# Moving the copy of the transposed row maxima from the vector engine to the scalar engine, and merging the two copies of the weighted sums

A Trainium2 kernel in raw Bass, reviewed for correctness before it was run.

## The reference

~~~python
import numpy as np
import jax
import jax.numpy as jnp
def _softmax(x, axis=-1):
    return jax.nn.softmax(x, axis=axis)
def _gelu(x):
    return jax.nn.gelu(x, approximate=True)
def _silu(x):
    return jax.nn.silu(x)
def _sigmoid(x):
    return jax.nn.sigmoid(x)
def _layernorm(x, axis=-1, eps=1e-05):
    m = jnp.mean(x, axis=axis, keepdims=True)
    v = jnp.var(x, axis=axis, keepdims=True)
    return (x - m) / jnp.sqrt(v + eps)
def _scatter_add(tgt, idx, src, axis=0):
    return tgt.at[idx].add(src)
def _segment_sum(src, seg, n):
    return jax.ops.segment_sum(src, seg, n)
kernel_name = 'mk_cond_seq_d2_seqx_r8_a44a9b'
def setup_inputs(seed: int=0):
    np.random.seed(seed)
    _w = jnp.asarray
    def _rec_inputs():
        import jax
        import jax.numpy as jnp
        _rk = jax.random.key(seed)
        x = 7.22e-05 + 1 * jax.random.normal(jax.random.fold_in(_rk, 1), (16, 128, 128), jnp.float32)
        _lenS = 128 - jax.random.randint(jax.random.fold_in(_rk, 7), (16,), 0, max(1, 128 // 4) + 1, jnp.int32)
        _lenS2 = 128 - jax.random.randint(jax.random.fold_in(_rk, 8), (16,), 0, max(1, 128 // 4) + 1, jnp.int32)
        cond_1024 = 0.0061147 + 1.02565 * jax.random.normal(jax.random.fold_in(_rk, 11), (16, 128), jnp.float32)
        _validS = jnp.arange(128)[None, :] < _lenS[:, None]
        _validS2 = jnp.arange(128)[None, :] < _lenS2[:, None]
        _causal = jnp.tril(jnp.ones((128, 128), dtype=bool))
        mask_BxS_bk1 = jnp.broadcast_to(_validS[:, :], (16, 128))
        return (x, cond_1024, mask_BxS_bk1)
    x, cond_1024, mask_BxS_bk1 = _rec_inputs()
    def _L0_cond_setup():
        import jax, jax.numpy as jnp
        import numpy as np
        DIM = 128
        MLP_RATIO = 4
        EPS = 1e-06
        def rmsnorm(x, w):
            return x * jax.lax.rsqrt(jnp.mean(x * x, axis=-1, keepdims=True) + EPS) * w
        def film(x, cond, w, b):
            ss = cond @ w + b
            scale, shift = jnp.split(ss, 2, axis=-1)
            return x * (1.0 + scale[:, None, :]) + shift[:, None, :]
        key = jax.random.key(seed)
        ks = jax.random.split(key, 16)
        B, N, D = (4, 256, DIM)
        H = D * MLP_RATIO
        s = lambda fan_in: 1.0 / np.sqrt(fan_in)
        return {'x': jax.random.normal(ks[0], (B, N, D), jnp.float32), 'cond': jax.random.normal(ks[1], (B, D), jnp.float32), 'norm1_w': jnp.ones((D,), jnp.float32), 'film1_w': jax.random.normal(ks[2], (D, 2 * D), jnp.float32) * s(D), 'film1_b': jnp.zeros((2 * D,), jnp.float32), 'q_w': jax.random.normal(ks[3], (D, D), jnp.float32) * s(D), 'q_b': jnp.zeros((D,), jnp.float32), 'k_w': jax.random.normal(ks[4], (D, D), jnp.float32) * s(D), 'k_b': jnp.zeros((D,), jnp.float32), 'v_w': jax.random.normal(ks[5], (D, D), jnp.float32) * s(D), 'v_b': jnp.zeros((D,), jnp.float32), 'proj_w': jax.random.normal(ks[6], (D, D), jnp.float32) * s(D), 'proj_b': jnp.zeros((D,), jnp.float32), 'norm2_w': jnp.ones((D,), jnp.float32), 'film2_w': jax.random.normal(ks[7], (D, 2 * D), jnp.float32) * s(D), 'film2_b': jnp.zeros((2 * D,), jnp.float32), 'mlp_w1': jax.random.normal(ks[8], (D, H), jnp.float32) * s(D), 'mlp_b1': jnp.zeros((H,), jnp.float32), 'mlp_w2': jax.random.normal(ks[9], (H, D), jnp.float32) * s(H), 'mlp_b2': jnp.zeros((D,), jnp.float32)}
    _L0_cond_all = _L0_cond_setup()
    _L0_cond_in = {k: v for k, v in _L0_cond_all.items() if k in ('norm1_w', 'film1_w', 'film1_b', 'q_w', 'q_b', 'k_w', 'k_b', 'v_w', 'v_b', 'proj_w', 'proj_b', 'norm2_w', 'film2_w', 'film2_b', 'mlp_w1', 'mlp_b1', 'mlp_w2', 'mlp_b2')}
    del _L0_cond_all
    def _L1_cond_setup():
        import jax, jax.numpy as jnp
        import numpy as np
        B, N, C = (8, 128, 128)
        H = 16
        HD = C // H
        MLP = 4 * C
        EPS = 1e-06
        def _layernorm(x):
            mu = jnp.mean(x, axis=-1, keepdims=True)
            var = jnp.mean((x - mu) ** 2, axis=-1, keepdims=True)
            return (x - mu) * jax.lax.rsqrt(var + EPS)
        def _modulate(x, shift, scale):
            return x * (1.0 + scale[:, None, :]) + shift[:, None, :]
        def _attention(x, padding_mask, qkv_w, qkv_b, proj_w, proj_b):
            b, n, cdim = x.shape
            qkv = x @ qkv_w.T + qkv_b
            qkv = qkv.reshape(b, n, 3, H, HD).transpose(2, 0, 3, 1, 4)
            q, k, v = (qkv[0], qkv[1], qkv[2])
            scale = HD ** (-0.5)
            attn = jnp.einsum('bhnd,bhmd->bhnm', q, k) * scale
            mask = padding_mask[:, None, :] & padding_mask[:, :, None]
            attn = jnp.where(mask[:, None, :, :], attn, -1000000000.0)
            attn = jax.nn.softmax(attn, axis=-1)
            out = jnp.einsum('bhnm,bhmd->bhnd', attn, v)
            out = out.transpose(0, 2, 1, 3).reshape(b, n, cdim)
            return out @ proj_w.T + proj_b
        key = jax.random.key(seed)
        ks = jax.random.split(key, 12)
        x = jax.random.normal(ks[0], (B, N, C), dtype=jnp.float32)
        c = jax.random.normal(ks[1], (B, C), dtype=jnp.float32)
        lengths = jax.random.randint(ks[2], (B,), N // 2, N + 1)
        padding_mask = jnp.arange(N)[None, :] < lengths[:, None]
        s = 0.02
        qkv_w = jax.random.normal(ks[3], (3 * C, C), dtype=jnp.float32) * s
        qkv_b = jnp.zeros((3 * C,), dtype=jnp.float32)
        proj_w = jax.random.normal(ks[4], (C, C), dtype=jnp.float32) * s
        proj_b = jnp.zeros((C,), dtype=jnp.float32)
        fc1_w = jax.random.normal(ks[5], (MLP, C), dtype=jnp.float32) * s
        fc1_b = jnp.zeros((MLP,), dtype=jnp.float32)
        fc2_w = jax.random.normal(ks[6], (C, MLP), dtype=jnp.float32) * s
        fc2_b = jnp.zeros((C,), dtype=jnp.float32)
        ada_w = jax.random.normal(ks[7], (6 * C, C), dtype=jnp.float32) * s
        ada_b = jnp.zeros((6 * C,), dtype=jnp.float32)
        return {'x': x, 'c': c, 'padding_mask': padding_mask, 'qkv_w': qkv_w, 'qkv_b': qkv_b, 'proj_w': proj_w, 'proj_b': proj_b, 'fc1_w': fc1_w, 'fc1_b': fc1_b, 'fc2_w': fc2_w, 'fc2_b': fc2_b, 'ada_w': ada_w, 'ada_b': ada_b}
    _L1_cond_all = _L1_cond_setup()
    _L1_cond_in = {k: v for k, v in _L1_cond_all.items() if k in ('qkv_w', 'qkv_b', 'proj_w', 'proj_b', 'fc1_w', 'fc1_b', 'fc2_w', 'fc2_b', 'ada_w', 'ada_b')}
    del _L1_cond_all
    return {'x': x, 'cond_1024': cond_1024, 'mask_BxS_bk1': mask_BxS_bk1, 'L0_cond_norm1_w': _L0_cond_in['norm1_w'], 'L0_cond_film1_w': _L0_cond_in['film1_w'], 'L0_cond_film1_b': _L0_cond_in['film1_b'], 'L0_cond_q_w': _L0_cond_in['q_w'], 'L0_cond_q_b': _L0_cond_in['q_b'], 'L0_cond_k_w': _L0_cond_in['k_w'], 'L0_cond_k_b': _L0_cond_in['k_b'], 'L0_cond_v_w': _L0_cond_in['v_w'], 'L0_cond_v_b': _L0_cond_in['v_b'], 'L0_cond_proj_w': _L0_cond_in['proj_w'], 'L0_cond_proj_b': _L0_cond_in['proj_b'], 'L0_cond_norm2_w': _L0_cond_in['norm2_w'], 'L0_cond_film2_w': _L0_cond_in['film2_w'], 'L0_cond_film2_b': _L0_cond_in['film2_b'], 'L0_cond_mlp_w1': _L0_cond_in['mlp_w1'], 'L0_cond_mlp_b1': _L0_cond_in['mlp_b1'], 'L0_cond_mlp_w2': _L0_cond_in['mlp_w2'], 'L0_cond_mlp_b2': _L0_cond_in['mlp_b2'], 'L1_cond_qkv_w': _L1_cond_in['qkv_w'], 'L1_cond_qkv_b': _L1_cond_in['qkv_b'], 'L1_cond_proj_w': _L1_cond_in['proj_w'], 'L1_cond_proj_b': _L1_cond_in['proj_b'], 'L1_cond_fc1_w': _L1_cond_in['fc1_w'], 'L1_cond_fc1_b': _L1_cond_in['fc1_b'], 'L1_cond_fc2_w': _L1_cond_in['fc2_w'], 'L1_cond_fc2_b': _L1_cond_in['fc2_b'], 'L1_cond_ada_w': _L1_cond_in['ada_w'], 'L1_cond_ada_b': _L1_cond_in['ada_b']}
def reference(x, cond_1024, mask_BxS_bk1, L0_cond_norm1_w, L0_cond_film1_w, L0_cond_film1_b, L0_cond_q_w, L0_cond_q_b, L0_cond_k_w, L0_cond_k_b, L0_cond_v_w, L0_cond_v_b, L0_cond_proj_w, L0_cond_proj_b, L0_cond_norm2_w, L0_cond_film2_w, L0_cond_film2_b, L0_cond_mlp_w1, L0_cond_mlp_b1, L0_cond_mlp_w2, L0_cond_mlp_b2, L1_cond_qkv_w, L1_cond_qkv_b, L1_cond_proj_w, L1_cond_proj_b, L1_cond_fc1_w, L1_cond_fc1_b, L1_cond_fc2_w, L1_cond_fc2_b, L1_cond_ada_w, L1_cond_ada_b):
    import jax
    import jax.numpy as jnp
    def _L0_cond_ref(x, cond, norm1_w, film1_w, film1_b, q_w, q_b, k_w, k_b, v_w, v_b, proj_w, proj_b, norm2_w, film2_w, film2_b, mlp_w1, mlp_b1, mlp_w2, mlp_b2):
        import jax, jax.numpy as jnp
        import numpy as np
        DIM = 128
        MLP_RATIO = 4
        EPS = 1e-06
        def rmsnorm(x, w):
            return x * jax.lax.rsqrt(jnp.mean(x * x, axis=-1, keepdims=True) + EPS) * w
        def film(x, cond, w, b):
            ss = cond @ w + b
            scale, shift = jnp.split(ss, 2, axis=-1)
            return x * (1.0 + scale[:, None, :]) + shift[:, None, :]
        B, N, D = x.shape
        x_in = x
        h = film(rmsnorm(x, norm1_w), cond, film1_w, film1_b)
        Q = h @ q_w + q_b
        K = h @ k_w + k_b
        V = h @ v_w + v_b
        scores = jnp.einsum('bnd,bmd->bnm', Q, K) * D ** (-0.5)
        attn = jax.nn.softmax(scores, axis=-1)
        out = jnp.einsum('bnm,bmd->bnd', attn, V)
        x = x_in + (out @ proj_w + proj_b)
        x_in = x
        h = film(rmsnorm(x, norm2_w), cond, film2_w, film2_b)
        h = jax.nn.gelu(h @ mlp_w1 + mlp_b1, approximate=False) @ mlp_w2 + mlp_b2
        return x_in + h
    def _L1_cond_ref(x, c, padding_mask, qkv_w, qkv_b, proj_w, proj_b, fc1_w, fc1_b, fc2_w, fc2_b, ada_w, ada_b):
        import jax, jax.numpy as jnp
        import numpy as np
        B, N, C = (8, 128, 128)
        H = 16
        HD = C // H
        MLP = 4 * C
        EPS = 1e-06
        def _layernorm(x):
            mu = jnp.mean(x, axis=-1, keepdims=True)
            var = jnp.mean((x - mu) ** 2, axis=-1, keepdims=True)
            return (x - mu) * jax.lax.rsqrt(var + EPS)
        def _modulate(x, shift, scale):
            return x * (1.0 + scale[:, None, :]) + shift[:, None, :]
        def _attention(x, padding_mask, qkv_w, qkv_b, proj_w, proj_b):
            b, n, cdim = x.shape
            qkv = x @ qkv_w.T + qkv_b
            qkv = qkv.reshape(b, n, 3, H, HD).transpose(2, 0, 3, 1, 4)
            q, k, v = (qkv[0], qkv[1], qkv[2])
            scale = HD ** (-0.5)
            attn = jnp.einsum('bhnd,bhmd->bhnm', q, k) * scale
            mask = padding_mask[:, None, :] & padding_mask[:, :, None]
            attn = jnp.where(mask[:, None, :, :], attn, -1000000000.0)
            attn = jax.nn.softmax(attn, axis=-1)
            out = jnp.einsum('bhnm,bhmd->bhnd', attn, v)
            out = out.transpose(0, 2, 1, 3).reshape(b, n, cdim)
            return out @ proj_w.T + proj_b
        mod = jax.nn.silu(c) @ ada_w.T + ada_b
        shift_msa, scale_msa, gate_msa, shift_mlp, scale_mlp, gate_mlp = jnp.split(mod, 6, axis=1)
        h = _modulate(_layernorm(x), shift_msa, scale_msa)
        x = x + gate_msa[:, None, :] * _attention(h, padding_mask, qkv_w, qkv_b, proj_w, proj_b)
        h = _modulate(_layernorm(x), shift_mlp, scale_mlp)
        h = jax.nn.gelu(h @ fc1_w.T + fc1_b, approximate=True) @ fc2_w.T + fc2_b
        x = x + gate_mlp[:, None, :] * h
        return x
    x = _L0_cond_ref(x, cond_1024, L0_cond_norm1_w, L0_cond_film1_w, L0_cond_film1_b, L0_cond_q_w, L0_cond_q_b, L0_cond_k_w, L0_cond_k_b, L0_cond_v_w, L0_cond_v_b, L0_cond_proj_w, L0_cond_proj_b, L0_cond_norm2_w, L0_cond_film2_w, L0_cond_film2_b, L0_cond_mlp_w1, L0_cond_mlp_b1, L0_cond_mlp_w2, L0_cond_mlp_b2)
    x = _L1_cond_ref(x, cond_1024, mask_BxS_bk1, L1_cond_qkv_w, L1_cond_qkv_b, L1_cond_proj_w, L1_cond_proj_b, L1_cond_fc1_w, L1_cond_fc1_b, L1_cond_fc2_w, L1_cond_fc2_b, L1_cond_ada_w, L1_cond_ada_b)
    return x
_drawn_inputs = setup_inputs
def setup_inputs(seed=0):
    import zlib
    import numpy as np
    out = dict(_drawn_inputs(seed))
    spreads = {'L0_cond_norm1_w': (1.0, 0.2),
     'L0_cond_film1_b': (0.0, 0.1),
     'L0_cond_q_b': (0.0, 0.1),
     'L0_cond_k_b': (0.0, 0.8),
     'L0_cond_v_b': (0.0, 0.1),
     'L0_cond_proj_b': (0.0, 0.1),
     'L0_cond_norm2_w': (1.0, 0.2),
     'L0_cond_film2_b': (0.0, 0.1),
     'L0_cond_mlp_b1': (0.0, 0.1),
     'L0_cond_mlp_b2': (0.0, 0.1),
     'L1_cond_qkv_b': (0.0, 0.8),
     'L1_cond_proj_b': (0.0, 0.8),
     'L1_cond_fc1_b': (0.0, 0.8),
     'L1_cond_fc2_b': (0.0, 0.8),
     'L1_cond_ada_b': (0.0, 0.8)}
    factors = {'L1_cond_qkv_w': 8.0,
     'L1_cond_proj_w': 8.0,
     'L1_cond_fc1_w': 8.0,
     'L1_cond_fc2_w': 8.0,
     'L1_cond_ada_w': 5.363}
    for name, (base, spread) in spreads.items():
        noise = np.random.default_rng([zlib.crc32(name.encode()), seed]).standard_normal(out[name].shape)
        drawn = base * np.exp(spread * noise) if base else spread * noise
        out[name] = jnp.asarray(drawn.astype(out[name].dtype))
    for name, factor in factors.items():
        out[name] = (out[name] * factor).astype(out[name].dtype)
    return out
~~~

## The kernel before

This version passed the check below.

Parts that the change does not touch are left out, as marked.

~~~python
from contextlib import ExitStack
import concourse.bass as bass
from concourse import mybir
F32 = mybir.dt.float32
F32R = mybir.dt.float32r
BF16 = mybir.dt.bfloat16
I32 = mybir.dt.int32
ALU = mybir.AluOpType
ACT = mybir.ActivationFunctionType
AX = mybir.AxisListType
B, N, C = 16, 128, 128
H, HD = 16, 8
F = 4 * C
FC = F // C
G = 4
EPS = 1e-6
MASKED = -1e9
MASK_ROW, MAX_ROW = 1, 2
TILE, STEP = 32, 4
LEAD = 7
S_BANK = (0, 1, 0, 4)
T_BANK = (2, 5, 2, 3)
UP_BANK = (5, 2, 3, 0, 1) + (4, 2, 3, 0, 1) * 3
DOWN_BANK = (5, 7)
_W = [("cond", B), ("film1", 2 * C), ("cols0", 16), ("film2", 2 * C), ("qt", C), ("kt", C), ("vt", C),
# ... lines 26 to 31 left out
W_ALL = _n
_R = [("proj_b", C), ("mlp_b2", C), ("proj1_b", C), ("fc2_b", C), ("gate_b", 2 * C)]
# ... lines 34 to 37 left out
R_ALL = _n
def build(nc, x, weights, rows, mask, gates, out):
    with ExitStack() as ctx:
        def sb(name, shape, dt=F32):
            return ctx.enter_context(nc.sbuf_tensor(name, shape, dt))
        def sem(name):
            return ctx.enter_context(nc.semaphore(name))
        W = sb("W", [128, W_ALL])
        R = sb("R", [128, R_ALL])
# ... lines 47 to 94 left out
        aug_rows = nc.dram_tensor("aug_rows", (3, B, N), F32, kind="Internal").ap()
# ... lines 96 to 102 left out
        nm = [sb(f"nm{u}", [N, 16]) for u in range(2)]
        nmT = [sb(f"nmT{u}", [16, N]) for u in range(2)]
        pT = [shared[:, 4 * u:4 * u + 4] for u in range(2)]
        oT = [sb(f"oT{u}", [128, 2, N]) for u in range(2)]
        rden = [sb(f"rden{u}", [N, 16]) for u in range(2)]
        on = [sb(f"on{u}", [N, 16, HD]) for u in range(2)]
# ... lines 109 to 111 left out
        ps = ctx.enter_context(nc.psum_tensor("ps", [128, 8, 512], F32))
# ... lines 113 to 123 left out
        COL = {"q_b": 0, "k_b": 1, "v_b": 2, "n1": 3, "n2": 4, "film1": 5, "film2": 7, "mlp_b1": 9}
        COL1 = {"ada": 0, "v_b": 6, "fc1": 7, "q_b": 11, "k_b": 12}
        names = """x_in0 x_in1 x_in2 x_in3 w_film w_film2 w_attn0 w_ada w_mlp0 w_block1 rows_in mask_in mask_rin gate_out gate_in y_out
# ... lines 127 to 130 left out
            c_pow c_xb c_gp c_xc c_Tx c_h c_Q c_K c_V c_q c_k c_v c_qs c_ks c_vh
            c_S c_max c_NT c_nm c_nms0 c_nms1 c_T c_exp c_PV c_oT c_T2 c_rden c_on c_T3 c_onT c_pr c_at c_ga c_res c_st
            d_var d_pow d_xn d_xb d_T d_h d_M1 d_gelu d_M2 d_gm d_gp d_res d_w2""".split()
        s = {n: sem(n) for n in names}
        PER_GROUP = 2 * G + 2
# ... lines 136 to 138 left out
        FILM_BANK = (2, 7)
        K_BANK = (7, 6, 6, 6)
        V_BANK = (4, 6, 6, 6)
        block = ctx.enter_context(nc.Block())
        @block.sync
        def _(sp):
# ... lines 145 to 182 left out
            def shift(b):
                sp.wait_ge(s["c_nm"], b + 1)
                sp.dma_start(q_pad[MAX_ROW:128:TILE, :, b], nmT[b % 2][:]).then_inc(s["c_nms" + "01"[b % 2]], 16)
            spread_q(0)
            spread_k(0)
# ... lines 188 to 200 left out
        def _(pe):
# ... lines 202 to 284 left out
            def b_down_last():
                pe.wait_ge(s["c_nm"], 2)
                for f in range(FC):
                    ins = mm(ps[:, 6, 0:C], hid[1][:, f, G - 1], w("mlp2", C, C * f),
                             start=(f == 0), stop=(f == FC - 1), skip_group_check=True)
                ins.then_inc(s["b_M2"], 1)
            def d_up(g, f):
                n = FC * g + f
                pe.wait_ge(s["d_h"], g + 1)
                if n == 5:
                    pe.wait_ge(s["c_oT"], 2 * B)
                elif n > 5:
                    pe.wait_ge(s["d_gelu"], n - 4)
# ... lines 298 to 384 left out
            def turn_maxima(b):
                pe.wait_ge(s["c_max"], 4 * b + 4)
                nc.tensor.transpose(ps[0:16, 6 if b else 7, 3 * N:4 * N], nm[b % 2][:], ident[:]).then_inc(s["c_NT"], 1)
            def weighted(b, to):
                v = vx[b // G % 2][:, b % G].rearrange("n (e j s c) -> n e j s c", e=2, j=4, s=2)
# ... lines 390 to 396 left out
            def back_a(b):
                pe.wait_ge(s["c_oT"], 2 * b + 2)
                if b == 0:
                    pe.wait_ge(s["b_res"], 5)
                if b:
                    pe.wait_ge(s["c_on"], b)
                for e in range(2):
                    ins = nc.tensor.transpose(ps[:, 6, 128 * e:128 * e + 128], oT[b % 2][:, e], ident[:])
                ins.then_inc(s["c_T2"], 1)
            def back_b(b):
# ... lines 407 to 413 left out
            def between(b):
# ... lines 415 to 417 left out
                if b == 13:
                    pe.wait_ge(s["c_oT"], 2 * (b - 3))
                    back_b(b - 5)
                    back_c(b - 6)
# ... lines 422 to 449 left out
            def project(b):
                g = b // G + 1
                if g < B // G and b % G < 3 and b != 2:
                    if b:
                        pe.wait_ge(s["c_nm"], b)
                    if b >= 4:
                        pe.wait_ge(s["c_on"], b - 3)
# ... lines 457 to 541 left out
            b_down(3, range(3))
            pe.wait_ge(s["c_nm"], 1)
            turn_x(LEAD + 1)
            pe.wait_ge(s["c_q"], 2)
            project(1)
            for b in range(2, B):
# ... lines 548 to 551 left out
                if b == 12:
                    pe.wait_ge(s["c_nm"], b)
                    pe.wait_ge(s["c_on"], b - 3)
                    m_norm("d_", 0, 6)
# ... lines 556 to 594 left out
            pe.wait_ge(s["c_on"], B)
            m_norm("d_", 2, 6)
            for f in range(1, FC):
                d_up(1, f)
            d_down(0, 5)
            for f in range(FC):
                d_up(2, f)
            m_norm("d_", 3, 6)
            pe.wait_ge(s["c_at"], B)
            d_down(1, 7)
            for f in range(FC):
                d_up(3, f)
            d_down(2, 5)
            d_down(3, 7, range(2))
            pe.wait_ge(s["d_h"], 4)
            d_last(2, 6)
            d_last(3, 2)
        @block.scalar
        def _(act):
            a = nc.scalar.activation
            act.dma_start(W[:, 0:W_AT["film2"]], weights[:, 0:W_AT["film2"]]).then_inc(s["w_film"], 16)
            act.dma_start(W[:, W_AT["film2"]:W_AT["qt"]], weights[:, W_AT["film2"]:W_AT["qt"]]).then_inc(s["w_film2"], 16)
            act.dma_start(mask_ri[:], mask).then_inc(s["mask_rin"], 16)
            act.wait_ge(s["x_in0"], 16)
            for j in range(2, G):
                a(gtmp[:, j], xs[:, j], ACT.Square, accum_out=first_sum[:, j - 2:j - 1]).then_inc(s["a_sq0"], 1)
            act.wait_ge(s["w_film"], 16)
            a(cond_e[:], w("cond", B), ACT.Exp, scale=-1.0).then_inc(s["silu_e"], 1)
            act.wait_ge(s["ident_ok"], 2)
            a(bcol[:], ident[:], ACT.Identity, bias=col("cols0", COL["v_b"]), scale=0.0).then_inc(s["bcol_ok"], 1)
            def affine(p, g, k, src, js=range(G)):
                act.wait_ge(s[p + "T"], g + 1)
                for j in js:
                    b = G * g + j
                    ins = a(hT[g % 2][:, j], src[:, j], ACT.Identity, bias=shift[:, k, b:b + 1],
                            scale=scale[:, k, b:b + 1])
                ins.then_inc(s[p + "h"], 1)
            def a_q(g):
                act.wait_ge(s["a_Q"], g + 1)
                a(qT[g % 2], bank(1), ACT.Identity, bias=query_key).then_inc(s["a_qT"], 1)
            def a_v(g):
                act.wait_ge(s["a_V"], g + 1)
                a(v0[g % 2][:], a_products, ACT.Copy).then_inc(s["a_v"], 1)
            def a_exp(g):
                u = g % 2
                act.wait_ge(s["a_true"], 2 * g + 2)
                for j in range(G):
                    a(p0[u][:, j], bank(4 + 3 * u)[:, j], ACT.Exp, bias=emax[:, u, j:j + 1],
                      accum_out=aden[:, u, j:j + 1]).then_inc(s["a_exp"], 1)
            act.wait_ge(s["x_in1"], 16)
            act.wait_ge(s["a_sq0"], 2)
            for j in range(G):
                a(gtmp[:, j], xs[:, G + j], ACT.Square, accum_out=square_sum[:, j:j + 1]).then_inc(s["a_sq"], 1)
            act.wait_ge(s["fold_mm"], 1)
            a(folded[:, C:2 * C + 3], ps[:, 6, 2 * N:3 * N + 3], ACT.Copy, scale=C ** -0.5).then_inc(s["fold_ok"], 1)
            act.wait_ge(s["film_ok"], 1)
            affine("a_", 0, 0, bank(4), range(2, G))
            act.wait_ge(s["wvp_mm"], 1)
            a(wvp[:, 0:C], ps[:, 5, 0:C], ACT.Copy).then_inc(s["wvp_ok"], 1)
            act.wait_ge(s["a_pow"], 2)
            for j in range(2, G):
                ins = a(xn[1][:, j], xs[:, G + j], ACT.Copy, scale=rstd[:, 0, G + j:G + j + 1])
            ins.then_inc(s["a_xa"], 1)
            a_q(0)
            affine("a_", 1, 0, bank(0))
            a_v(0)
            for g in range(4):
                a_exp(g)
                if g < 3:
                    a_q(g + 1)
                if g < 2:
                    affine("a_", g + 2, 0, bank(0))
                if g < 3:
                    a_v(g + 1)
                if g == 2:
                    affine("b_", 0, 1, bank(4))
            def b_gelus(g, fs=range(FC)):
                for f in fs:
                    act.wait_ge(s["b_M1"], FC * g + f + 1)
                    if g > 1:
                        act.wait_ge(s["b_M2"], g - 1)
                    a(hid[g % 2][:, f], bank(f), ACT.Gelu, bias=col("cols0", COL["mlp_b1"] + f)).then_inc(s["b_gelu"], 1)
            b_gelus(0)
            affine("b_", 1, 1, bank(4))
            b_gelus(1, range(2))
            affine("b_", 2, 1, bank(4))
            b_gelus(1, range(2, FC))
            b_gelus(2)
            affine("b_", 3, 1, bank(4))
            def front_h(b):
                act.wait_ge(s["c_Tx"], {0: G, G: LEAD + 1}.get(b, b + 1))
                act.wait_ge(s["ada_ok"], 1)
                src = ps[:, 6, N * (b % G):N * (b % G) + N] if b < LEAD + 1 else ps[:, 7, 2 * N:3 * N]
                a(hc[b // G % 2][:, b % G], src, ACT.Identity, bias=shift[:, 2, b:b + 1],
                  scale=scale[:, 2, b:b + 1]).then_inc(s["c_h"], 1)
            def front_k(g):
                act.wait_ge(s["c_K"], g + 1)
                if g:
                    act.wait_ge(s["c_ks"], 16 * g)
                a(k_sb[:], bank(K_BANK[g]), ACT.Identity, bias=col("cols1", COL1["k_b"])).then_inc(s["c_k"], 1)
            def second_v(half):
                v = ps[:, 7, 0:2 * N].rearrange("n (a k d) -> n a k d", k=2, d=HD)
                slots = vx[1][:].rearrange("n b (a z) -> n (b a) z", z=64)[:, 16 * half:16 * half + 16]
                for k in range(2):
                    ins = a(slots[:, :, 48 * k:48 * k + HD], v[:, :, k], ACT.Copy)
                ins.then_inc(s["c_v" if half else "c_vh"], 1)
            def front_v(g):
                act.wait_ge(s["c_V"], g + 1 if g < 2 else g)
                v = ps[:, V_BANK[g], :].rearrange("n (a k d) -> n a k d", k=2, d=HD)
                slots = vx[g % 2][:].rearrange("n b (a z) -> n (b a) z", z=64)
                for k in range(2):
                    ins = a(slots[:, :, 48 * k:48 * k + HD], v[:, :, k], ACT.Copy)
                ins.then_inc(s["c_v"], 1)
            def weights_of(b, r, of):
                act.wait_ge(s["c_T"], 2 * b + (1 if b < B - 2 and r > 1 or r == 2 else 2))
                a(pT[b % 2][:, r], bank(of), ACT.Exp, scale=HD ** -0.5).then_inc(s["c_exp"], 1)
            def turned_o(b):
                act.wait_ge(s["c_T3"], b + 1)
                if b:
                    act.wait_ge(s["c_pr"], b)
                else:
                    act.wait_ge(s["c_Tx"], LEAD + 6)
                a(onT[b % 2][:], ps[:, 7, N:2 * N], ACT.Copy).then_inc(s["c_onT"], 1)
            def back_o(b):
                act.wait_ge(s["c_PV"], b + 1)
                for e in range(2):
                    a(oT[b % 2][:, e], ps[:, 7, N * e:N * e + N], ACT.Copy).then_inc(s["c_oT"], 1)
            def projected(b):
                act.wait_ge(s["c_pr"], b + 1)
                if b > 1:
                    act.wait_ge(s["c_ga"], b - 1)
                a(attn[b % 2][:], ps[:, 7, 0:C], ACT.Copy).then_inc(s["c_at"], 1)
            def step(b):
                if b >= 2:
                    weights_of(b - 2, 2, T_BANK[2])
                    if b < 6:
                        weights_of(b - 2, 3, T_BANK[3])
                if b >= 5:
                    turned_o(b - 5)
                if 0 < b and b + LEAD < B:
                    front_h(b + LEAD)
                if b in (2, 3):
                    second_v(b - 2)
                if b >= 6:
                    projected(b - 6)
                    weights_of(b - 2, 3, T_BANK[3])
                if b >= 2:
                    weights_of(b - 2, 0, T_BANK[0])
                    weights_of(b - 2, 1, T_BANK[1])
                if b >= 3:
                    back_o(b - 3)
                if b % G == 1 and b // G + 1 < B // G:
                    front_k(b // G + 1)
                elif b % G == 2 and b > 2 and b // G + 1 < B // G:
                    front_v(b // G + 1)
            def d_gelu(g, f):
                n = FC * g + f
                act.wait_ge(s["d_M1"], n + 1)
                if g > 1:
                    act.wait_ge(s["d_M2"], (g - 1) * 2)
                a(hid[g % 2][:, f], bank(UP_BANK[n]), ACT.Gelu_apprx_tanh, bias=col("cols1", COL1["fc1"] + f))\
                    .then_inc(s["d_gelu"], 1)
            for b in range(G):
                front_h(b)
            front_k(0)
            b_gelus(3)
            act.wait_ge(s["c_vinit"], 2)
            front_v(0)
            for b in range(G, 2 * G):
                front_h(b)
            act.wait_ge(s["spare_ok"], 1)
            a(spare[:], spare[:], ACT.Exp)
            for b in range(1, B):
                step(b)
                if b == 12:
                    affine("d_", 0, 3, bank(6))
            def last_exps(b):
                for r in (2, 3, 0, 1):
                    weights_of(b, r, r)
            last_exps(B - 2)
            turned_o(B - 5)
            projected(B - 6)
            last_exps(B - 1)
            turned_o(B - 4)
            projected(B - 5)
            a(spare[:], spare[:], ACT.Gelu_apprx_tanh)
            turned_o(B - 3)
            projected(B - 4)
            d_gelu(0, 0)
            d_gelu(0, 1)
            turned_o(B - 2)
            projected(B - 3)
            d_gelu(0, 2)
            turned_o(B - 1)
            projected(B - 2)
            d_gelu(0, 3)
            projected(B - 1)
            for g in range(1, 4):
                for f in range(FC):
                    d_gelu(g, f)
        @block.vector
        def _(dve):
            v = nc.vector
            v.memset(half[:], -0.5).then_inc(s["half_ok"], 1)
            v.memset(spare[:], 0.0).then_inc(s["spare_ok"], 1)
            def batch_statistics(k, g, js):
                base = stats_end(k, g) - PER_GROUP
                if base:
                    dve.wait_ge(s["stats_ok"], base)
                for j in js:
                    v.bn_stats(bn[:, j], xs[:, G * g + j]).then_inc(s["stats_ok"], 1)
            def statistics(k, g):
                batch_statistics(k, g, range(G))
                moments(k, g)
            def moments(k, g):
                ok = s["stats_ok"]
                base = stats_end(k, g) - PER_GROUP
                for j in range(G):
                    dve.wait_ge(ok, base + j + 1)
                    v.bn_aggr(agg[:, j], bn[:, j]).then_inc(ok, 1)
                ve = var_eps[:, k, G * g:G * g + G]
                dve.wait_ge(ok, base + 2 * G)
                if k < 2:
                    v.tensor_tensor(mean_sq[:], agg[:, :, 0], agg[:, :, 0], ALU.mult).then_inc(ok, 1)
                    dve.wait_ge(ok, base + 2 * G + 1)
                    v.scalar_tensor_tensor(out=ve, in0=agg[:, :, 1], scalar=EPS, in1=mean_sq[:], op0=ALU.add, op1=ALU.add)\
                        .then_inc(ok, 1)
                else:
                    v.tensor_copy(mean[:, 0, G * g:G * g + G], agg[:, :, 0]).then_inc(ok, 1)
                    v.tensor_scalar(ve, agg[:, :, 1], EPS, None, ALU.add).then_inc(ok, 1)
            def d_norm(g):
                dve.wait_ge(s["d_pow"], g + 1)
                if g > 1:
                    dve.wait_ge(s["d_T"], g - 1)
                for j in range(G):
                    b = G * g + j
                    ins = v.tensor_scalar(xn[g % 2][:, j], xs[:, b], stat[:, b, 0:1], rstd[:, 3, b:b + 1],
                                          ALU.subtract, ALU.mult)
                ins.then_inc(s["d_xn"], 1)
            def film(k):
                dve.wait_ge(s["film_mm"], k + 1)
                c, n = (("film1", "n1"), ("film2", "n2"))[k]
                v.tensor_scalar(scale[:, k, :], ps[:, FILM_BANK[k], 2 * B * k:2 * B * k + B], col("cols0", COL[c]), 1.0,
                                ALU.add, ALU.add).then_inc(s["film_one"], 1)
                v.tensor_scalar(shift[:, k, :], ps[:, FILM_BANK[k], 2 * B * k + B:2 * B * k + 2 * B],
                                col("cols0", COL[c] + 1), None, ALU.add).then_inc(s["film_one"], 1)
                dve.wait_ge(s["film_one"], 2 * k + 2)
                v.tensor_scalar(scale[:, k, :], scale[:, k, :], col("cols0", COL[n]), None, ALU.mult)\
                    .then_inc(s["film_ok"], 1)
            dve.wait_ge(s["x_in0"], 16)
            for j in range(2):
                v.bn_stats(bn[:, j], xs[:, j]).then_inc(s["a_first"], 1)
            for j in range(2):
                dve.wait_ge(s["a_first"], j + 1)
                v.bn_aggr(agg[:, j], bn[:, j]).then_inc(s["a_first"], 1)
            dve.wait_ge(s["a_first"], 4)
            v.tensor_tensor(mean_sq[:, 0:2], agg[:, 0:2, 0], agg[:, 0:2, 0], ALU.mult).then_inc(s["a_first"], 1)
            dve.wait_ge(s["a_first"], 5)
            v.scalar_tensor_tensor(out=var_eps[:, 0, 0:2], in0=agg[:, 0:2, 1], scalar=EPS, in1=mean_sq[:, 0:2],
                                   op0=ALU.add, op1=ALU.add).then_inc(s["a_first"], 1)
            film(0)
            dve.wait_ge(s["a_pow"], 1)
            for j in (1, 3):
                v.tensor_scalar(xn[0][:, j], xs[:, j], rstd[:, 0, j:j + 1], None, ALU.mult).then_inc(s["a_xd"], 1)
            dve.wait_ge(s["a_TA"], 1)
            dve.wait_ge(s["film_ok"], 1)
            for j in range(2):
                ins = v.tensor_scalar(hT[0][:, j], bank(0)[:, j], scale[:, 0, j:j + 1], shift[:, 0, j:j + 1],
                                      ALU.mult, ALU.add)
            ins.then_inc(s["a_hd"], 1)
            dve.wait_ge(s["x_in2"], 16)
            statistics(0, 2)
            dve.wait_ge(s["wvp_mm"], 2)
            dve.wait_ge(s["rows_in"], 16)
            v.tensor_tensor(bias_a[:], ps[:, 6, 0:C], row("proj_b"), ALU.add).then_inc(s["bias_ok"], 1)
            film(1)
            dve.wait_ge(s["silu_e"], 1)
            v.tensor_scalar(cond_s[:], cond_e[:], 1.0, None, ALU.add).then_inc(s["silu_one"], 1)
            dve.wait_ge(s["silu_one"], 1)
            v.reciprocal(cond_r[:], cond_s[:]).then_inc(s["silu_one"], 1)
            dve.wait_ge(s["silu_one"], 2)
            v.tensor_tensor(silu[:], w("cond", B), cond_r[:], ALU.mult).then_inc(s["silu_ok"], 1)
            def a_max(g):
                u = g % 2
                dve.wait_ge(s["a_S"], g + 1)
                v.tensor_reduce(amax[:, u, :], bank(4 + 3 * u), AX.X, ALU.max, negate=True).then_inc(s["a_max"], 1)
                dve.wait_ge(s["a_max"], g + 1)
                dve.wait_ge(s["a_v"], g + 1)
                row_term = a_products[:, :, C]
                v.scalar_tensor_tensor(out=amax[:, u, :], in0=amax[:, u, :], scalar=query_bias, in1=row_term,
                                       op0=ALU.subtract, op1=ALU.subtract).then_inc(s["a_true"], 1)
                dve.wait_ge(s["a_true"], 2 * g + 1)
                v.scalar_tensor_tensor(out=emax[:, u, :], in0=amax[:, u, :], scalar=query_bias, in1=row_term,
                                       op0=ALU.add, op1=ALU.add).then_inc(s["a_true"], 1)
            def a_turn(g):
                dve.wait_ge(s["a_PT"], g + 1)
                v.tensor_copy(pT0[g % 2][:], bank(5)).then_inc(s["a_pT"], 1)
            def a_residual(g):
                u = g % 2
                dve.wait_ge(s["a_exp"], G * (g + 1))
                v.reciprocal(arden[:, u, :], aden[:, u, :]).then_inc(s["a_rden"], 1)
                dve.wait_ge(s["a_rden"], g + 1)
                dve.wait_ge(s["a_xb"], g + 1)
                dve.wait_ge(s["a_PV"], g + 1)
                for j in range(G):
                    b = G * g + j
                    v.scalar_tensor_tensor(out=xs[:, b], in0=bank(6)[:, j], scalar=arden[:, u, j:j + 1], in1=xb[:, b],
                                           op0=ALU.mult, op1=ALU.add).then_inc(s["a_res"], 1)
            a_max(0)
            dve.wait_ge(s["x_in3"], 16)
            statistics(0, 3)
            a_turn(0)
            for g in range(1, 4):
                a_max(g)
                a_residual(g - 1)
                dve.wait_ge(s["a_res"], G * g)
                batch_statistics(1, g - 1, range(G))
                a_turn(g)
                moments(1, g - 1)
            a_residual(3)
            dve.wait_ge(s["a_res"], 4 * G)
            statistics(1, 3)
            def b_residual(g):
                b = G * g
                dve.wait_ge(s["b_M2"], g + 1)
                dve.wait_ge(s["b_xb"], g + 1)
                n = 3 if g == 3 else G
                v.tensor_tensor(xs[:, b:b + n], bank(5)[:, 0:n], xb[:, b:b + n], ALU.add).then_inc(s["b_res"], 1)
                dve.wait_ge(s["b_res"], g + 1)
            def last_residual():
                dve.wait_ge(s["b_M2"], 5)
                v.tensor_tensor(xs[:, B - 1], ps[:, 6, 0:C], xb[:, B - 1], ALU.add).then_inc(s["b_res"], 1)
                dve.wait_ge(s["b_res"], 5)
            def d_residual(g, j, n):
                b = G * g + j
                dve.wait_ge(s["d_M2"], 2 * g + (j + n) // 2)
                rows = slice(j, j + n)
                o = bank(DOWN_BANK[g % 2])[:, rows]
                v.tensor_tensor(gmul[g % 2][:, rows], o, gate[:, b:b + n, 1, :], ALU.mult).then_inc(s["d_gm"], 1)
                dve.wait_ge(s["d_gm"], g + 1 + j // 2)
                dve.wait_ge(s["d_xb"], g + 1)
                v.tensor_tensor(xs[:, b:b + n], gmul[g % 2][:, rows], xb[:, b:b + n], ALU.add).then_inc(s["d_res"], 1)
            dve.wait_ge(s["ada_mm"], 1)
            for n, j in enumerate((1, 4, 0, 3)):
                dst = scale[:, 2 + n, :] if n < 2 else shift[:, n, :]
                ins = v.tensor_scalar(dst, ps[:, 7, B * n:B * n + B], col("cols1", COL1["ada"] + j),
                                      1.0 if n < 2 else 0.0, ALU.add, ALU.add)
            ins.then_inc(s["ada_ok"], 1)
            v.tensor_tensor(gate_rows[:].rearrange("b g c -> b (g c)"), ps[0:B, 7, C:3 * C], row("gate_b", 2 * C)[0:B, :],
                            ALU.add).then_inc(s["gate_ok"], 1)
            v.tensor_tensor(pbias1[:], ps[:, 7, 3 * C:4 * C], row("proj1_b"), ALU.add).then_inc(s["pbias_ok"], 1)
            b_residual(0)
            statistics(2, 0)
            def front_q(g):
                dve.wait_ge(s["c_Q"], g + 1)
                dve.wait_ge(s["maskb_ok"], 1)
                if g:
                    dve.wait_ge(s["c_qs"], 16 * g)
                v.scalar_tensor_tensor(out=q_sb[:], in0=bank(6), scalar=col("cols1", COL1["q_b"]),
                                       in1=mask_b[:, G * g:G * g + G], op0=ALU.add, op1=ALU.mult).then_inc(s["c_q"], 1)
            def maximum(b, r, of):
                dve.wait_ge(s["c_S"], 2 * b + 1 + r // 2)
                v.tensor_reduce(nm[b % 2][:, 4 * r:4 * r + 4], bank(of), AX.X, ALU.max, negate=True).then_inc(s["c_max"], 1)
            def turned_max(b):
                dve.wait_ge(s["c_NT"], b + 1)
                v.tensor_copy(nmT[b % 2][:], ps[0:16, 6 if b else 7, 3 * N:4 * N]).then_inc(s["c_nm"], 1)
            def normalise(b):
                o = ps[:, 6, 0:256].rearrange("n (h z) -> n h z", z=16)
                dve.wait_ge(s["c_T2"], b + 1)
                v.reciprocal(rden[b % 2][:], o[:, :, HD]).then_inc(s["c_rden"], 1)
                dve.wait_ge(s["c_rden"], b + 1)
                v.tensor_tensor(on[b % 2][:], o[:, :, 0:HD], rden[b % 2][:].unsqueeze(2).broadcast_to((N, 16, HD)), ALU.mult)\
                    .then_inc(s["c_on"], 1)
            def next_statistics(b):
                dve.wait_ge(s["c_res"], b + 1)
                v.bn_stats(bn_c[:, b % 2], xs[:, b]).then_inc(s["c_st"], 1)
                dve.wait_ge(s["c_st"], 2 * b + 1)
                v.bn_aggr(stat[:, b], bn_c[:, b % 2]).then_inc(s["c_st"], 1)
            def step(b):
                maximum(b, 0, S_BANK[0])
                turned_max(b - 1)
                maximum(b, 1, S_BANK[1])
                if b == 3:
                    last_residual()
                    batch_statistics(2, 3, range(3, G))
                if b >= 4:
                    normalise(b - 4)
                maximum(b, 2, S_BANK[2])
                maximum(b, 3, S_BANK[3])
                if b % G == 0 and b // G + 1 < B // G:
                    front_q(b // G + 1)
                if b >= 6:
                    next_statistics(b - 6)
            def sums(b):
                dve.wait_ge(s["c_PV"], b + 1)
                v.tensor_copy(oT[b % 2][:].rearrange("c e n -> c (e n)"), ps[:, 4, 0:2 * N]).then_inc(s["c_oT"], 2)
            def d_affine(g, of):
                dve.wait_ge(s["d_T"], g + 1)
                for j in range(G):
                    b = G * g + j
                    ins = v.tensor_scalar(hT[g % 2][:, j], bank(of)[:, j], scale[:, 3, b:b + 1], shift[:, 3, b:b + 1],
                                          ALU.mult, ALU.add)
                ins.then_inc(s["d_h"], 1)
            b_residual(1)
            front_q(0)
            statistics(2, 1)
            for r in range(4):
                maximum(0, r, r)
            b_residual(2)
            turned_max(0)
            statistics(2, 2)
            front_q(1)
            for r in range(4):
                maximum(1, r, r)
            b_residual(3)
            for b in range(2, B):
                step(b)
                if b == 2:
                    batch_statistics(2, 3, range(3))
                elif b == 3:
                    moments(2, 3)
            turned_max(B - 1)
            normalise(B - 4)
            sums(B - 3)
            d_affine(1, 5)
            normalise(B - 3)
            next_statistics(B - 6)
            sums(B - 2)
            normalise(B - 2)
            next_statistics(B - 5)
            sums(B - 1)
            normalise(B - 1)
            d_norm(2)
            next_statistics(B - 4)
            next_statistics(B - 3)
            d_affine(2, 6)
            next_statistics(B - 2)
            next_statistics(B - 1)
            d_norm(3)
            d_residual(0, 0, G)
            d_affine(3, 6)
            for g in range(1, 3):
                d_residual(g, 0, G)
            d_residual(3, 0, 2)
            for j in (2, 3):
                b = 3 * G + j
                dve.wait_ge(s["d_M2"], 6 + j)
                dve.wait_ge(s["d_xb"], 4)
                v.tensor_tensor(xs[:, b], bank(6 if j == 2 else 2)[:, j], xb[:, b], ALU.add).then_inc(s["d_res"], 1)
        @block.gpsimd
        def _(pool):
            p = nc.gpsimd
            p.memset(ident[:], 0.0).then_inc(s["ident_ok"], 1)
            pool.wait_ge(s["ident_ok"], 1)
            p.affine_select(out=ident[:], in_=ident[:], compare_op=ALU.not_equal, fill=1.0, base=0,
                            pattern=[[-1, 128]], channel_multiplier=1).then_inc(s["ident_ok"], 1)
            p.memset(aug[:, 2, :], 1.0).then_inc(s["aug_ok"], 1)
            p.memset(gate[:, B // 2:B].rearrange("n b g c -> n (b g c)"), 0.0).then_inc(s["zero_ok"], 1)
            def root(k, g, signal):
                if k == 0 and g == 0:
                    pool.wait_ge(s["a_sq0"], 2)
                    p.tensor_scalar(var_eps[:, 0, 2:G], first_sum[:], 1.0 / C, EPS, ALU.mult, ALU.add).then_inc(s["a_ms0"], 1)
                    pool.wait_ge(s["a_ms0"], 1)
                    pool.wait_ge(s["a_first"], 6)
                elif k == 0 and g == 1:
                    pool.wait_ge(s["a_sq"], G)
                    p.tensor_scalar(var_eps[:, 0, G:2 * G], square_sum[:], 1.0 / C, EPS, ALU.mult, ALU.add).then_inc(s["a_ms"], 1)
                    pool.wait_ge(s["a_ms"], 1)
                elif k < 3:
                    pool.wait_ge(s["stats_ok"], stats_end(k, g))
                else:
                    pool.wait_ge(s["c_st"], 2 * G * (g + 1))
                    p.tensor_scalar(var_eps[:, k, G * g:G * g + G], stat[:, G * g:G * g + G, 1], 1.0, EPS, ALU.mult, ALU.add)\
                        .then_inc(s["d_var"], 1)
                    pool.wait_ge(s["d_var"], g + 1)
                pool.wait_ge(s["half_ok"], 1)
                p.tensor_tensor(rstd[:, k, G * g:G * g + G], var_eps[:, k, G * g:G * g + G], half[:, 0:G], ALU.pow)\
                    .then_inc(signal, 1)
            def bias_add(g, bias, signal):
                b = G * g
                p.tensor_tensor(xb[:, b:b + G], xs[:, b:b + G], bias.unsqueeze(1).broadcast_to((N, G, C)), ALU.add)\
                    .then_inc(signal, 1)
            def norm(k, g, p_, js=range(G)):
                root(k, g, s[p_ + "pow"])
                pool.wait_ge(s[p_ + "pow"], g + 1)
                if g > 1:
                    pool.wait_ge(s[p_ + "T"], g - 1)
                elif k == 1:
                    pool.wait_ge(s["a_T"], g + 3)
                for j in js:
                    b = G * g + j
                    ins = p.tensor_scalar(xn[g % 2][:, j], xs[:, b], rstd[:, k, b:b + 1], 0.0, ALU.mult, ALU.add)
                ins.then_inc(s[p_ + "xn"], 1)
            pool.wait_ge(s["ident_ok"], 2)
            pool.wait_ge(s["w_film"], 16)
            p.tensor_scalar(qcol[:], ident[:], 0.0, col("cols0", COL["q_b"]), ALU.mult, ALU.add).then_inc(s["qcol_ok"], 1)
            root(0, 0, s["a_pow"])
            pool.wait_ge(s["a_pow"], 1)
            for j in (0, 2):
                p.tensor_scalar(xn[0][:, j], xs[:, j], rstd[:, 0, j:j + 1], 0.0, ALU.mult, ALU.add).then_inc(s["a_xn"], 1)
            norm(0, 1, "a_", range(2))
            norm(0, 2, "a_")
            pool.wait_ge(s["bias_ok"], 1)
            bias_add(0, bias_a[:], s["a_xb"])
            norm(0, 3, "a_")
            for g in range(1, 4):
# ... lines 1101 to 1201 left out
def kernel(**inputs):
# ... lines 1203 to 1234 left out
    aps = [nc.dram_tensor(n, v.shape, mybir.dt.from_np(v.dtype), kind="ExternalInput").ap() for n, v in in_map.items()]
    gates = nc.dram_tensor("gates", (B, 2 * C), F32, kind="Internal").ap()
    out = nc.dram_tensor("out", (N, B, C), F32, kind="ExternalOutput").ap()
# ... lines 1238 to 1241 left out
~~~

## The change

The change takes work off the vector engine in the second layer's attention loop. In each steady step the scalar engine now copies the transposed maxima of the previous batch out of PSUM bank 6 into `nmT`; the vector engine keeps only the first and the last of these copies. To pay for the added work, `back_o` copies both halves of the weighted sums in one 256-column activation that raises `c_oT` by 2.

~~~diff
--- before.py
+++ after.py
@@ -716,18 +716,21 @@
                     act.wait_ge(s["c_Tx"], LEAD + 6)
                 a(onT[b % 2][:], ps[:, 7, N:2 * N], ACT.Copy).then_inc(s["c_onT"], 1)
             def back_o(b):
                 act.wait_ge(s["c_PV"], b + 1)
-                for e in range(2):
-                    a(oT[b % 2][:, e], ps[:, 7, N * e:N * e + N], ACT.Copy).then_inc(s["c_oT"], 1)
+                a(oT[b % 2][:].rearrange("c e n -> c (e n)"), ps[:, 7, 0:2 * N], ACT.Copy).then_inc(s["c_oT"], 2)
             def projected(b):
                 act.wait_ge(s["c_pr"], b + 1)
                 if b > 1:
                     act.wait_ge(s["c_ga"], b - 1)
                 a(attn[b % 2][:], ps[:, 7, 0:C], ACT.Copy).then_inc(s["c_at"], 1)
+            def act_turned(b):
+                act.wait_ge(s["c_NT"], b + 1)
+                a(nmT[b % 2][:], ps[0:16, 6, 3 * N:4 * N], ACT.Copy).then_inc(s["c_nm"], 1)
             def step(b):
                 if b >= 2:
                     weights_of(b - 2, 2, T_BANK[2])
+                    act_turned(b - 1)
                     if b < 6:
                         weights_of(b - 2, 3, T_BANK[3])
                 if b >= 5:
                     turned_o(b - 5)
@@ -971,9 +974,8 @@
                 dve.wait_ge(s["c_st"], 2 * b + 1)
                 v.bn_aggr(stat[:, b], bn_c[:, b % 2]).then_inc(s["c_st"], 1)
             def step(b):
                 maximum(b, 0, S_BANK[0])
-                turned_max(b - 1)
                 maximum(b, 1, S_BANK[1])
                 if b == 3:
                     last_residual()
                     batch_statistics(2, 3, range(3, G))
~~~

## The check

The check is the build for the chip, then a run in the instruction-level simulator with its race detector on. The run must end, and the outputs must be finite and agree with the reference within bounds. The ways it can end:

A. it passes
B. a data race: two accesses to the same memory (SBUF, PSUM or DRAM) that nothing orders, a PSUM bank conflict among them
C. a semaphore race: a wait that different increments can meet, or an increment or clear that is not ordered with a wait and can change what the wait sees
D. deadlock or hang: instructions wait on each other for ever, whether the build finds the cycle, the simulator stops, or the run times out
E. NaN or inf turns up in an output or on the way
F. wrong values: finite, but they differ from the reference by more than the check allows
G. a read of memory that was never written or still holds another tile's data, or an access out of bounds
H. the build refuses the kernel: no space, an operand or instruction that the hardware rules do not allow, or a check of the builder such as low-precision accumulation
I. the chip stops the program with an error

## The review, before the run

**Merged `back_o`.** `oT[b % 2][:].rearrange("c e n -> c (e n)")` and `ps[:, 7, 0:2 * N]` are both 128 x 256, the form `sums` already uses. Every visible `c_oT` wait is even (`2 * b + 2`, `2 * (b - 3)`, `2 * B`), so an increment of 2 meets the same waits. Safe.

**Counts on `c_nm`.** DVE raises it for batch 0, ACT for 1 to 14 (`step(2)` to `step(15)`), and DVE for 15, giving 16 in all. Increment 1 precedes increment 2: `turned_max(0)`, then `maximum(1, *)`, then `c_max` 8, then `turn_maxima(1)`, then `c_NT` 2. Increment 16 should follow 15 through PE waits such as `back_a(12)`, which needs `back_o(12)`, issued after `act_turned(14)`. Those PE lines are partly hidden.

**`nmT` reuse.** `act_turned(b - 1)` follows `weights_of(b - 2, 2)`, so PE has already consumed half of the shifted maxima of b-2. The DMA that read the same `nmT` slot for b-3 is therefore finished. Safe.

**`nm` reuse.** DVE no longer waits on `c_NT` in the loop. `maximum(b, 0)` still waits for S(b), which should follow `turn_maxima(b - 2)` on PE. Probably safe.

**Deadlock.** ACT now waits for `c_NT` after the first transposed-score half of b-2. It would lock if PE waited for `c_nm >= b` (in `project`, or at `b == 12`) before issuing that half. ACT's order suggests the half comes first.

**Bank 6, the place of least trust.** Among its users in step b are:
- PE `back_a(b - 4)`, which writes columns 0:256
- PE `turn_maxima(b - 1)`, which writes 384:512
- DVE `normalise(b - 4)`, which reads 0:256
- the maxima copy, which reads 384:512

The columns are disjoint, but the bank and quadrant 0 are shared. The Trainium skill's page "PSUM — Partial Sum Buffer" states that two engines in one bank and quadrant collide even at different columns, reads against reads included.

The old code plainly orders by bank. `front_h(0)` waits for all four transposes. `turned_o(0)` waits for `c_Tx >= LEAD + 6`, which has no data reason.

Before, one DVE queue held the order: `maximum(b, 0)`, `turned_max(b - 1)` (which waits `c_NT >= b`), `maximum(b, 1)`, `normalise(b - 4)`. Both reads were on one engine, and `normalise` could not start until `turn_maxima(b - 1)` had finished writing. Removing `turned_max` from DVE's `step` removes that edge.

With b = 4:
- DVE reaches `normalise(0)` after `c_S >= 9` and `c_T2 >= 1`. Neither mentions `c_NT`.
- ACT runs `act_turned(3)` after `c_NT >= 4`. Nothing orders these two reads of bank 6; each may run during the other.
- If PE issues `back_a(0)` before `turn_maxima(3)`, and S(4) before it too, the PE write of `turn_maxima(3)` is also unordered with `normalise(0)`.
- If PE issues `turn_maxima(3)` first, `back_a(0)` waits only for `c_oT >= 2` (ACT's step 3) and `b_res >= 5`. Its write can then meet `act_turned(3)`.

Step 3 has the same shape. `last_residual` reads `ps[:, 6, 0:C]` after `b_M2 >= 5`, while `act_turned(2)` reads bank 6 and `turn_maxima(2)` may still be writing it. Formerly `turned_max(2)` came first on the same queue.

The next step's `back_a(b - 3)` is covered: its `c_oT` wait implies `act_turned(b - 1)`. `project(b)` waits for both `c_nm` and `c_on`. Neither orders ACT against DVE inside step b.

**Numerics.** An fp32 ACT Copy in place of a DVE copy changes nothing. Shapes (16 x 128) agree, and nothing uninitialised is read.

The only way through is a checker that ignores read/read bank sharing, together with a PE order that puts both writes before S(b).

Chances: A 0.20, B 0.66, C 0.04, D 0.06, E 0.005, F 0.015, G 0.005, H 0.01, I 0.005.

Forecast: B.

## The result

The version failed with a data race.

~~~text
PsumBankConflict: PSUM bank conflict (core 0): DVE READ(ps) and the earlier PE WRITE(ps) both use PSUM bank 6, partitions 0-31, and nothing orders them: the earlier instruction is PE instruction #313 and engine DVE is only synchronized with PE instructions through #311. Two engines may not access one 2048-byte PSUM bank within the same 32-partition quadrant at the same time, reads included and whether or not their bytes overlap (here partitions 0-15 on PE and 0-127 on DVE): the bank is one single-ported RAM per partition and the hardware does not arbitrate. On trn2 the NEFF runs to completion and NRT reports TRAINIUM_NC_ERROR_TYPE_PSUM_COLLISION (NRT_EXEC_COMPLETED_WITH_ERR, code 1004), a colliding read can return corrupted data and a colliding Activation or DVE write is mostly dropped; measured for every pairing of a PE write, an Activation read or write and a DVE read or write in one block, clean across quadrants and across banks. Order the two with a semaphore wait, or put them on different banks. (neuron-cc's scheduler fences such pairs, in a pass concourse does not run; Tile serializes the accesses to each PSUM bank.)
Prior Instruction I-579 :  PE Matmult wait:S[c_max]>=12 out=[dt.float32@ps_set+3456:[[4096, 16], [1, 128]]] in=[dt.float32@ident_set:[[128, 128], [1, 128]], dt.float32@nm0_set:[[16, 128], [1, 16]]] start_tensor_calc=True stop_tensor_calc=True is_transpose=True tile_size=(128, 32) tile_position=(0, 0)  update:S[c_NT]++1
Current Instruction I-2644 : DVE TensorTensor wait:S[b_M2]>=5 out=[dt.float32@xs_set+1920:[[2048, 128], [1, 128]]] in=[dt.float32@ps_set+3072:[[4096, 128], [1, 128]], dt.float32@xb_set+1920:[[2048, 128], [1, 128]]] op=AluOpType.add  update:S[b_res]++1
~~~

## The repair

A later version passed the same check. Against the failing version:

~~~diff
--- before.py
+++ after.py
@@ -970,18 +970,20 @@
                     .then_inc(s["c_on"], 1)
             def next_statistics(b):
                 dve.wait_ge(s["c_res"], b + 1)
                 v.bn_stats(bn_c[:, b % 2], xs[:, b]).then_inc(s["c_st"], 1)
                 dve.wait_ge(s["c_st"], 2 * b + 1)
                 v.bn_aggr(stat[:, b], bn_c[:, b % 2]).then_inc(s["c_st"], 1)
             def step(b):
                 maximum(b, 0, S_BANK[0])
                 maximum(b, 1, S_BANK[1])
+                if b >= 3:
+                    dve.wait_ge(s["c_nm"], b)
                 if b == 3:
                     last_residual()
                     batch_statistics(2, 3, range(3, G))
                 if b >= 4:
                     normalise(b - 4)
                 maximum(b, 2, S_BANK[2])
                 maximum(b, 3, S_BANK[3])
                 if b % G == 0 and b // G + 1 < B // G:
                     front_q(b // G + 1)
~~~

## Why

**The fault.** In the failing version DVE's `step(b)` no longer calls `turned_max(b - 1)`. Besides copying the maxima, that call waited with `dve.wait_ge(s["c_NT"], b + 1)`. Called with b - 1 in step b, this meant `c_NT` of at least b, so DVE could not go on until PE had finished `turn_maxima(b - 1)`. The change moved the copy to ACT as `act_turned`, and the wait went with it. DVE kept its other reads of the same PSUM bank.

**How the message comes about.**
- The prior instruction waits for `c_max` of 12. In `turn_maxima` the wait is `4 * b + 4`, so b = 2. Its output offset 3456 is 6 * 512 + 384, which is bank 6 from column 384 on, over 16 partitions.
- The current instruction waits for `b_M2` of 5 and reads offset 3072 = 6 * 512. That is `last_residual`, reading `ps[:, 6, 0:C]`, and it runs only under `if b == 3:`.
- The columns are disjoint, but both instructions use bank 6 in partitions 0-31.

In step 3 DVE now does `maximum(3, 0)` and `maximum(3, 1)`, each waiting for `c_S` of 7, and then `last_residual`. The `b_M2` wait covers `b_down_last`, which itself waits only for `c_nm` of 2, the copy for batch 1. None of these waits depends on `turn_maxima(2)`, which raises `c_NT` to 3. The tool says the same: DVE is synchronized with PE through #311, and the transpose is #313.

It follows that the PE instruction that raises `c_S` to 7 stands at #311 or earlier, ahead of the transpose. Waiting for the first half of the scores of batch 3 therefore could not stand in for the lost edge.

**The repair.** It adds only two lines, after `maximum(b, 1, S_BANK[1])`:

`if b >= 3:`
`dve.wait_ge(s["c_nm"], b)`

Increment 1 of `c_nm` comes from DVE's `turned_max(0)`. Increments 2 to 15 come from ACT's `act_turned(1)` to `act_turned(14)`, in order. So `c_nm` of b means that `act_turned(b - 1)` has finished. That copy itself waited for `c_NT` of b, so PE's transpose has finished too. At b = 3 this orders `turn_maxima(2)` and `act_turned(2)` before `last_residual`. From b = 4 on it does the same for `normalise(b - 4)`. In steps 4 and 8 the bank-6 read in `front_q` also stands after it.

In the other direction, `turn_maxima(b)` waits for all four maxima of b, the last two of which stand after the reads of `last_residual` and `normalise` in DVE's queue. The read in `front_q` stands after those maxima, so this wait does not cover it; the change did not touch what orders it against later PE writes.

The guard starts at 3 because in `step(2)` neither `last_residual` nor `normalise` runs. This is a real ordering by semaphore, so it cures the fault. `act_turned` and the merged `back_o` are unchanged in the passing version, so neither of them needed correcting.

**What is not settled.** A wait on `c_NT` alone would order the reported pair but leave ACT's and DVE's reads of bank 6 unordered; not run. The run reported one conflict, so whether `normalise` against `act_turned` or against a PE write would have been reported in later steps is not shown. Which PE instruction #311 is cannot be told from what is printed.

## On a chip

Yes, if the two accesses overlap in time: the tool message says that the program then ends with status 1004 and that a colliding read can return corrupted data, which here would spoil the residual of batch 15 in `xs[:, B - 1]`. The Trainium skill's page "PSUM — Partial Sum Buffer" reports such collisions measured on trn2, at disjoint columns of a bank too. Whether the two would meet on a given run is not shown.

## The review in hindsight

The forecast was right. The deciding step was "Removing `turned_max` from DVE's `step` removes that edge", reached by asking what the deleted call had ordered besides making its copy. The review then named the pair that the tool reported: `last_residual` reading `ps[:, 6, 0:C]` while "`turn_maxima(2)` may still be writing it".

One flaw is in the order of the argument. The worked case was b = 4 with `normalise(0)`, while step 3, which comes earlier and did fail, got a short paragraph that did not trace what `b_M2 >= 5` guarantees. The printed `b_down_last` would have helped: it waits for `c_nm` of 2, which guarantees the copy of batch 1 and asks nothing of batch 2. Its place in PE's queue relative to `turn_maxima(2)`, which also matters, is among the lines left out; the tool's #311 and #313 settle it.

The remark that DVE's and ACT's reads of bank 6 are unordered is borne out for step 3 by the code together with the tool's #311 and #313, and the repair's choice of `c_nm` orders that pair as well; the run did not report it.

## What to carry to other kernels

When an instruction moves to another engine, its wait moves too, so list what later instructions on the old queue relied on that wait for. In PSUM count users by bank and 32-partition quadrant, not by column, and count reads against reads on different engines. Where the old engine still uses the bank, check whether it waits on the semaphore of the moved instruction, which carries the producer's completion if that instruction waited for the producer. Check too that the next write to the bank waits for the old engine's reads, and that a new wait closes no cycle.
